# Hot/cold token embedding, causal attention and a top-2 mixture-of-experts layer

A Trainium2 kernel in raw Bass, and a series of changes to it. Each change is traced through the code, then its result is given.

Five engine programs run side by side and meet only through counting semaphores, many of which are first raised by HEAD = 16. The first phase counts the hot token ids with matmuls, looks up a hot or cold row for each of 16 token tiles, gathers the rows, projects the cold ones, normalises, and stores the sums from hot_all to h_dram. In passes 7 to 13 of that phase's tile loop the first projection pieces pass one by one through PSUM bank 7, and those of q and k are split into high and low parts, which DMAs stack into q_stack[0] and k_stack[0]. Attention then runs eight units of 32 steps, in which scores, row minima, exp, turned probabilities and head sums are pipelined over the engines. The attention buffers reuse the bytes that `tok_ctx.close()` frees, so semaphores and the placement of the buffers keep them off embedding data still being read; the expert layer follows.

## The inputs

The reference program's inputs, by name, type and shape:

~~~text
x: int32 [2, 1024]
L0_tok_hot_token_ids: int32 [8000]
L0_tok_hot_emb_w: float32 [8000, 512]
L0_tok_cold_emb_w: float32 [24000, 128]
L0_tok_proj_w: float32 [512, 128]
L0_attn_w_project: float32 [1536, 512]
L0_attn_w_out: float32 [512, 512]
L0_ffn_Wr: float32 [16, 512]
L0_ffn_bias: float32 [16]
L0_ffn_Wg: float32 [16, 512, 256]
L0_ffn_Wu: float32 [16, 512, 256]
L0_ffn_Wd: float32 [16, 256, 512]
L0_ffn_sWg: float32 [512, 256]
L0_ffn_sWu: float32 [512, 256]
L0_ffn_sWd: float32 [256, 512]
~~~

## The kernel

This version passes the check below. Parts that the changes do not touch are left out, as marked.

~~~python
from contextlib import ExitStack
import concourse.bass as bass
from concourse import mybir
F32 = mybir.dt.float32
F32R = mybir.dt.float32r
BF16 = mybir.dt.bfloat16
I32 = mybir.dt.int32
U32 = mybir.dt.uint32
ALU = mybir.AluOpType
ACT = mybir.ActivationFunctionType
AX = mybir.AxisListType
P = 128
VOCAB, NUM_HOT, NUM_COLD = 32000, 8000, 24000
BATCH, SEQ, D = 2, 1024, 512
T = BATCH * SEQ
NT = T // P
KC = D // P
LATENT = 128
HEADS, HD = 16, 32
GROUPS, GH = HEADS // 4, 4
ATT_SCALE = float(HD) ** -0.5
QT = SEQ // P
LN_EPS = 1e-5
E, TOPK, FF = 16, 2, 256
W_EPS = 1e-9
HI = VOCAB // 256
HOT_P, HOT_C = 125, 64
SKIP = 100000.0
TILES = TOPK * T // P + E - 1
WRING = 4
LAG = 1
EARLY_LOOKS = 12
FIRST_FILL = {7: 0, 8: 2, 9: 4, 11: 1, 12: 3, 13: 5}
SPLIT0 = 5
SLOT_RING = 6
SLOT0 = 6
PSLOTS = 2
GATHER_AHEAD = 4
ZERO_PARTS = 4
class Chain:
    def __init__(self, eng, sem, start=0):
        self.eng, self.sem, self.n = eng, sem, start
# ... lines 43 to 46 left out
def build(nc, a, out):
    ctx = ExitStack()
    with ctx:
        def sb(name, shape, dt=F32, where=ctx):
            return where.enter_context(nc.sbuf_tensor(name, shape, dt))
        def sem(name):
            return ctx.enter_context(nc.semaphore(name))
# ... lines 54 to 59 left out
        half_neg = sb("half_neg", [P, 1])
        iota_e = sb("iota_e", [P, E])
        iota_p128 = sb("iota_p128", [P, T // P])
        iota_j = sb("iota_j", [P, TILES])
        iota_f = sb("iota_f", [P, P])
        tok_no1 = sb("tok_no1", [P, NT])
        upto_e = sb("upto_e", [P, E, E])
        psum = ctx.enter_context(nc.psum_tensor("psum", [P, 8, 512], F32))
        def bank(i, n=1):
            return psum[:, i:i + n, :].rearrange("p a n -> p (a n)")
        xn2_dram = nc.dram_tensor("xn2_scratch", [T, D], F32, kind="Internal").ap()
        h_dram = nc.dram_tensor("h_scratch", [T, D], F32, kind="Internal").ap()
        xnT = sb("xnT", [P, KC, T])
        tok_ctx = ExitStack()
        tk = lambda name, shape, dt=F32: sb(name, shape, dt, tok_ctx)
        oh_hi = tk("oh_hi", [HOT_P, HOT_C, HI], BF16)
        oh_hi_row = tk("oh_hi_row", [HOT_P, HOT_C, HI], BF16)
        oh_lo = tk("oh_lo", [HOT_P, HOT_C, 256], BF16)
        tk("stack_room", [P, HOT_C * 256 - HOT_C * 2], BF16)
        row_over_chunk = tk("row_over_chunk", [HOT_P, HOT_C])
        hot_ids = tk("hot_ids", [HOT_P, HOT_C], I32)
        tok_ids = tk("tok_ids", [P, NT], I32)
        hot_f = tk("hot_f", [HOT_P, HOT_C])
        hot_wrap = tk("hot_wrap", [HOT_P, HOT_C])
        hot_hi = tk("hot_hi", [HOT_P, HOT_C])
        hot_lo = tk("hot_lo", [HOT_P, HOT_C])
        hot_i = tk("hot_i", [HOT_P, 2, HOT_C], I32)
        row64 = tk("row64", [HOT_P, 1])
        chunk1 = tk("chunk1", [HOT_P, HOT_C])
        tok_f = tk("tok_f", [P, NT])
        tok_wrap = tk("tok_wrap", [P, NT])
        tok_i = tk("tok_i", [P, 3, NT], I32)
        tok_hi = tk("tok_hi", [P, NT])
        tok_lo = tk("tok_lo", [P, NT])
        seen = tk("seen", [HI, 256])
        seen_n = tk("seen_n", [HI, 1])
        seen_b = tk("seen_b", [HI, 1], BF16)
        rank_i = tk("rank_i", [HI, 3, 256], I32)
        tab_a = tk("tab_a", [HI, 512], BF16)
        tab_b = tk("tab_b", [HI, 256], BF16)
        tab_c = tk("tab_c", [HI, 1], BF16)
        tok_oh = tk("tok_oh", [P, NT, HI], BF16)
        tok_ohT = tk("tok_ohT", [HI, NT, P], BF16)
        prod = tk("prod", [P, 2, 2, 256])
        below = tk("below", [P, NT])
        hot_no = tk("hot_no", [P, NT])
        tmp_a = tk("tmp_a", [P, NT])
        tmp_b = tk("tmp_b", [P, NT])
        hot_row = tk("hot_row", [P, NT], I32)
        cold_row = tk("cold_row", [P, NT], I32)
        projT = tk("projT", [LATENT, D])
        hot_all = tk("hot_all", [P, NT, D])
        cold_all = tk("cold_all", [P, NT, LATENT])
        hot_vec = [hot_all[:, i, :] for i in range(NT)]
        cold_lat = [cold_all[:, i, :] for i in range(NT)]
        cold_T = tk("cold_T", [P, 2, P])
        stats = tk("stats", [P, 2, 6])
        mv = tk("mv", [P, 2, 2])
        rstd = tk("rstd", [P, 2])
        xn = tk("xn", [P, 2, D])
        tok_ctx.close()
        attnT = sb("attnT", [P, GROUPS * T])
        att_ctx = ExitStack()
        ak = lambda name, shape, dt=F32: sb(name, shape, dt, att_ctx)
        w_unit = ak("w_unit", [P, KC, 3 * P])
        full = ak("full", [P, 2, 512])
        part_hi = ak("part_hi", [P, 2, SEQ], F32R)
        part_lo = ak("part_lo", [P, 2, SEQ], F32R)
        q_stack, k_stack, v_unit = [], [], []
        for b in range(BATCH):
# ... lines 130 to 252 left out
        s_fill = sem("projection_ready")
        s_fact = sem("projection_copied_by_act")
        s_fdve = sem("projection_copied_by_dve")
        s_hi = sem("high_parts_ready")
        s_lo = sem("low_parts_ready")
        s_stack = [sem(f"stacks_loaded{b}") for b in range(BATCH)]
        s_S = sem("scores_ready")
        s_M = sem("row_max_ready")
        s_E = sem("probs_ready")
        s_T = sem("probs_turned")
        s_Ca = sem("probsT_copied_by_act")
        s_Cd = sem("probsT_copied_by_dve")
        s_Zr = sem("z_reciprocal_ready")
        s_Z = sem("z_inverse_ready")
        s_PV = sem("heads_summed")
        s_ZR = sem("z_rows_ready")
        s_AT = sem("attnT_ready")
        s_in = sem("ids_loaded")
# ... lines 271 to 297 left out
        s_h = sem("h_ready")
        s_hst = sem("h_stored")
        s_var = sem("variance_ready")
        s_rstd = sem("rstd_ready")
# ... lines 302 to 305 left out
        BATCHES = 4
        PER = NT // BATCHES
        HEAD = 16
        STACKED = 16 * 8 * GH
        STEPS = QT * GH
        FILLS = 6
        def turned_banks(i):
            return 1 if i < 4 else 2
        def copier(i, h, k):
            return "dve" if k else "act"
        banks = [(i, h, k) for i in range(QT) for h in range(GH) for k in range(turned_banks(i))]
        UB = len(banks)
        UCOPY = {e: sum(copier(*x) == e for x in banks) for e in ("act", "dve")}
        def bank_no(i, h, k):
            return banks.index((i, h, k))
        def copies(e, upto):
            return sum(copier(*x) == e for x in banks[:upto])
        def wait_bank_free(pe, u, n):
# ... lines 324 to 326 left out
            e = copier(*x)
            pe.wait_ge(s_Ca if e == "act" else s_Cd, HEAD + v * UCOPY[e] + copies(e, m % UB + 1))
        def load_w(sp, g):
            sp.dma_start(w_unit[:, :, :], a["wqkv"][g] if isinstance(g, int) else
                         a["wqkv"][bass.ds(g, 1), :, :, :].rearrange("o p k n -> (o p) k n")).then_inc(s_w, 16)
        def stack(sp, u, b, sides=(0, 1), first=False):
            if not first:
                sp.wait_ge(s_S, HEAD + (u - 1) * STEPS)
            for side in sides:
                st = (q_stack, k_stack)[side][b]
                sp.wait_ge(s_lo, HEAD + (3 + side if first else 4 * u + 2 * side + 2))
                for r in range(4):
                    low = r % 2 if side == 0 else r // 2
                    src = part_lo if low else part_hi
                    for h in range(GH):
                        sp.dma_start(st[32 * r:32 * r + 32, h, :].bitcast(F32),
                                     src[32 * h:32 * h + 32, side, :].bitcast(F32)).then_inc(s_stack[b], 16)
        def att_sp(sp):
            def group(g, last):
                stack(sp, 2 * g + 1, 1)
                if not last:
                    sp.wait_ge(s_fill, HEAD + 2 * FILLS * (g + 1))
                    load_w(sp, g + 1)
                    stack(sp, 2 * g + 2, 0)
            with sp.Fori(0, GROUPS - 1) as g:
                group(g, False)
            group(GROUPS - 1, True)
        def look_bank(c):
            return bank(4 if c % 2 == 0 else 5 if c < EARLY_LOOKS else 7)
        def passed(pool):
            pool.sem_inc(s_passed, 1)
        def split_part(pool, u, b, side, half, loaded):
            c = slice(half * 512, half * 512 + 512)
            pool.wait_ge(s_fact if side == 0 else s_fdve, HEAD + 3 * u + half + 1)
            if loaded is not None:
                pool.wait_ge(s_stack[1 - b], loaded)
            passed(pool)
            pool.tensor_copy(part_hi[:, side, c], full[:, side, :]).then_inc(s_hi, 1)
            pool.wait_ge(s_hi, HEAD + 4 * u + 2 * side + half + 1)
            pool.tensor_tensor(part_lo[:, side, c], full[:, side, :],
                               part_hi[:, side, c].bitcast(F32), ALU.subtract).then_inc(s_lo, 1)
        def att_pool(pool):
            def split(u, b, loaded):
                for side in range(2):
                    for half in range(2):
                        split_part(pool, u, b, side, half, loaded)
            def group(g, last):
                split(2 * g + 1, 1, STACKED * (g + 1))
                if not last:
                    split(2 * g + 2, 0, STACKED * (g + 1))
            with pool.Fori(0, GROUPS - 1) as g:
                group(g, False)
            group(GROUPS - 1, True)
        def fill_evac(eng, who, u, f, b):
            src = bank(7)
            n = HEAD + FILLS * u + f + 1
            if f in (0, 1) and who == "act":
                eng.wait_ge(s_fill, n)
                eng.wait_ge(s_lo, HEAD + 4 * u + (f if f else -2))
                eng.activation(full[:, 0, :], src, ACT.Copy, scale=-ATT_SCALE).then_inc(s_fact, 1)
            if f in (2, 3) and who == "dve":
                eng.wait_ge(s_fill, n)
                eng.wait_ge(s_lo, HEAD + 4 * u + (3 if f == 3 else 0))
                eng.tensor_copy(full[:, 1, :], src).then_inc(s_fdve, 1)
            if f in (4, 5) and who == ("act", "dve")[f - 4]:
# ... lines 392 to 394 left out
                if who == "act":
                    eng.copy(dst, src).then_inc(s_fact, 1)
                else:
                    eng.tensor_copy(dst, src).then_inc(s_fdve, 1)
        def first_high(act, c):
            f = FIRST_FILL[c]
            n = list(FIRST_FILL.values()).index(f)
            side, half = f // 2, f % 2
            cols = slice(half * 512, half * 512 + 512)
            act.wait_ge(s_fill, HEAD + n + 1)
            if side == 0:
                act.activation(part_hi[:, 0, cols], bank(7), ACT.Copy, scale=-ATT_SCALE).then_inc(s_hi, 1)
            elif side == 1:
                act.copy(part_hi[:, 1, cols], bank(7)).then_inc(s_hi, 1)
            elif half == 0:
                act.copy(v_unit[0][:, 0:4, :].rearrange("p a n -> p (a n)"), bank(7)).then_inc(s_fact, 1)
        def first_low(dve, c):
            f = FIRST_FILL[c]
            n = list(FIRST_FILL.values()).index(f)
            side, half = f // 2, f % 2
            cols = slice(half * 512, half * 512 + 512)
            if side < 2:
                dve.wait_ge(s_hi, HEAD + 2 * half + side + 1)
                if side == 0:
                    dve.scalar_tensor_tensor(out=part_lo[:, 0, cols], in0=bank(7), scalar=-ATT_SCALE,
                                             in1=part_hi[:, 0, cols].bitcast(F32), op0=ALU.mult,
                                             op1=ALU.subtract).then_inc(s_lo, 1)
                else:
                    dve.tensor_tensor(part_lo[:, 1, cols], bank(7), part_hi[:, 1, cols].bitcast(F32),
                                      ALU.subtract).then_inc(s_lo, 1)
            elif half == 1:
                dve.wait_ge(s_fill, HEAD + n + 1)
                dve.tensor_copy(v_unit[0][:, 4:8, :].rearrange("p a n -> p (a n)"), bank(7)).then_inc(s_fdve, 1)
        def first_piece(pe, c):
# ... lines 429 to 433 left out
            elif f == 1:
                pe.wait_ge(s_fact, HEAD + 3)
            else:
                pe.wait_ge(s_lo, HEAD + {2: 1, 4: 2, 3: 3, 5: 4}[f])
            for k in range(KC):
                fill_products(pe, 0, f, k)
# ... lines 440 to 458 left out
        def att_pe(pe):
            def scores(u, b, n):
                i, h = n // GH, n % GH
                pe.wait_ge(s_E, HEAD + u * STEPS + n - 1)
                dst = bank(2 * (n % 2), 2)
                qs = q_stack[b][:, h, i * P:(i + 1) * P]
# ... lines 465 to 468 left out
            def turn(u, n):
                i, h = n // GH, n % GH
                pe.wait_ge(s_E, HEAD + u * STEPS + n + 1)
                for k in range(turned_banks(i)):
                    m = bank_no(i, h, k)
# ... lines 474 to 507 left out
            def first_scores(u, b, g):
                pe.wait_ge(s_stack[b], STACKED * (g + 1))
                pe.wait_ge(s_fact, HEAD + 3 * u + 3)
                pe.wait_ge(s_fdve, HEAD + 3 * u + 3)
                scores(u, b, 0)
# ... lines 513 to 521 left out
        def copy_turned(eng, who, u, n):
            i, h = n // GH, n % GH
            for k in range(turned_banks(i)):
# ... lines 525 to 531 left out
                if who == "act":
                    eng.copy(dst, src).then_inc(s_Ca, 1)
                else:
                    eng.tensor_copy(dst, src).then_inc(s_Cd, 1)
        def att_act(act):
            def exp(u, n):
                i, h = n // GH, n % GH
                act.wait_ge(s_M, HEAD + u * STEPS + n + 1)
                if n >= 2:
                    j, k = (n - 2) // GH, (n - 2) % GH
                    act.wait_ge(s_T, HEAD + u * UB + bank_no(j, k, turned_banks(j) - 1) + 1)
                else:
                    act.wait_ge(s_T, HEAD + u * UB - (2 if n == 0 else 0))
                act.wait_ge(s_Z, HEAD + u * QT + i - 1)
                act.activation(probs[n % PSLOTS][:, 0:(i + 1) * P], bank(2 * (n % 2), 2)[:, 0:(i + 1) * P], ACT.Exp,
                               bias=nmax[:, n % 4:n % 4 + 1], scale=-1.0,
                               accum_out=z_sum[:, i % 2, h:h + 1]).then_inc(s_E, 1)
            def z_row(u, i):
                act.wait_ge(s_PV, HEAD + u * QT + i + 1)
                act.wait_ge(s_AT, HEAD + u * QT + i - 1)
                act.copy(z_rows[:, i % 2, :], bank(6)[:, P:2 * P]).then_inc(s_ZR, 1)
            def unit(u, b, prev, nxt):
                for n in range(STEPS):
                    if n >= 2:
                        copy_turned(act, "act", u, n - 2)
                    elif prev:
                        copy_turned(act, "act", u - 1, STEPS + n - 2)
                    exp(u, n)
                    if nxt and (n - 2) % 5 == 4 % 5 and 0 <= (n - 2) // 5 - 0 < FILLS:
                        fill_evac(act, "act", u + 1, (n - 2) // 5 - 0, 1 - b)
                    if n % GH == 3:
                        if n > GH:
                            z_row(u, n // GH - 1)
                        elif prev:
                            z_row(u - 1, QT - 1)
            unit(0, 0, False, True)
            with act.Fori(0, GROUPS - 1) as g:
                unit(2 * g + 1, 1, True, True)
                unit(2 * g + 2, 0, True, True)
            last = 2 * GROUPS - 1
            unit(last, 1, True, False)
            for n in (STEPS - 2, STEPS - 1):
                copy_turned(act, "act", last, n)
            z_row(last, QT - 1)
        def att_dve(dve):
            def row_max(u, n):
                i = n // GH
                dve.wait_ge(s_S, HEAD + u * STEPS + n + 1)
                dve.wait_ge(s_E, HEAD + u * STEPS + n - 3)
                dve.sem_inc(s_dpassed, 1)
                row = bank(2 * (n % 2), 2)[:, 0:(i + 1) * P]
                dve.tensor_tensor_reduce(out=row, in0=row, in1=mask_row[:, (QT - 1 - i) * P:QT * P], scale=1.0,
                                         scalar=3.0e38, op0=ALU.add, op1=ALU.min,
                                         accum_out=nmax[:, n % 4:n % 4 + 1]).then_inc(s_M, 1)
            def z_invert(u, i):
                dve.wait_ge(s_E, HEAD + u * STEPS + GH * i + GH)
                dve.wait_ge(s_PV, HEAD + u * QT + i - 1)
                dve.reciprocal(z_rec[:, i % 2, :], z_sum[:, i % 2, :]).then_inc(s_Zr, 1)
                dve.wait_ge(s_Zr, HEAD + u * QT + i + 1)
                dve.tensor_copy(z_inv[:, i % 2, :, :],
                                z_rec[:, i % 2, :].unsqueeze(2).to_broadcast([P, GH, HD])).then_inc(s_Z, 1)
            def normalize(u, b, i, g):
                dve.wait_ge(s_ZR, HEAD + u * QT + i + 1)
                dst = attnT[:, bass.ds(g * T + (b * SEQ + i * P), P)]
                dve.tensor_tensor(dst, bank(6)[:, 0:P], z_rows[:, i % 2, :], ALU.mult).then_inc(s_AT, 1)
            def unit(u, b, g, pg, nxt):
                for n in range(STEPS):
                    row_max(u, n)
                    if nxt and (n - 2) % 5 == 4 % 5 and 0 <= (n - 2) // 5 - 0 < FILLS:
                        fill_evac(dve, "dve", u + 1, (n - 2) // 5 - 0, 1 - b)
                    if n >= 2:
                        copy_turned(dve, "dve", u, n - 2)
                    elif pg is not None:
                        copy_turned(dve, "dve", u - 1, STEPS + n - 2)
                    if n % GH == 0:
                        if n:
                            z_invert(u, n // GH - 1)
                        elif pg is not None:
                            z_invert(u - 1, QT - 1)
                    if n % GH == 3:
                        if n > GH:
                            normalize(u, b, n // GH - 1, g)
                        elif pg is not None:
                            normalize(u - 1, 1 - b, QT - 1, pg)
            unit(0, 0, 0, None, True)
            with dve.Fori(0, GROUPS - 1) as g:
                unit(2 * g + 1, 1, g, g, True)
                unit(2 * g + 2, 0, g + 1, g, True)
            last = 2 * GROUPS - 1
            unit(last, 1, GROUPS - 1, GROUPS - 1, False)
            for n in (STEPS - 2, STEPS - 1):
                copy_turned(dve, "dve", last, n)
            z_invert(last, QT - 1)
            normalize(last, 1, QT - 1, GROUPS - 1)
        def inv_std(pool, c):
            pool.wait_ge(s_var, c + 1)
            if c >= 2:
                pool.wait_ge(s_xn, c - 1)
            pool.tensor_tensor(rstd[:, c % 2:c % 2 + 1], mv[:, c % 2, 1:2], half_neg[:, :],
                               ALU.pow).then_inc(s_rstd, 1)
        ATT_DONE = HEAD + 2 * GROUPS * QT
        LAST = TILES - 1
        SHARED = NT
        PLANNED = 5
        def attn_tile(c):
            return attnT[:, :].rearrange("p (g t) -> p g t", g=GROUPS)[:, :, c * P:(c + 1) * P]
        def moe_sp(sp):
            units = 2 * GROUPS
            sp.wait_ge(s_hst, 16 * NT)
            sp.wait_ge(s_fill, HEAD + FILLS * units)
            sp.wait_ge(s_stack[1], STACKED * GROUPS)
            sp.wait_ge(s_fact, HEAD + FILLS // 2 * units)
            sp.wait_ge(s_fdve, HEAD + FILLS // 2 * units)
            sp.wait_ge(s_S, HEAD + STEPS * (units - 1))
            sp.wait_ge(s_PV, HEAD + QT * (units - 1))
            sp.dma_start(wo[:, :, :], a["woT"]).then_inc(s_wo, 16)
            for c in range(NT):
                if c == NT - KC:
                    sp.wait_ge(s_wolo, KC)
                sp.dma_start(acc[:, c, :], h_dram[c * P:(c + 1) * P, :]).then_inc(s_hl[c], 16)
            sp.dma_start(wr[:, :, :], a["wrT"]).then_inc(s_rtw, 16)
            sp.dma_start(bias[:, :], a["bias"]).then_inc(s_rtw, 16)
            sp.wait_ge(s_AT, ATT_DONE)
            sp.dma_start(ws_full[:, 0:KC, :], a["sgu"]).then_inc(s_sw, 16)
            sp.dma_start(ws_full[:, KC:KC + 2, :], a["sd"]).then_inc(s_sw, 16)
            for c in range(NT):
                sp.wait_ge(s_xn2, c + 1)
                sp.dma_start(xn2_dram[c * P:(c + 1) * P, :], xn2[:, c % 2, :]).then_inc(s_xst[c % 2], 16)
            def load(e, s):
                src_gu = a["wgu"][bass.ds(e, 1), :, :, :].rearrange("o p k n -> (o p) k n")
                src_dn = a["wd"][bass.ds(e, 1), :, :, :].rearrange("o p k n -> (o p) k n")
                sp.dma_start(w_gu[:, s, :, :], src_gu).then_inc(s_wl[s], 16)
                sp.dma_start(w_dn[:, s, :, :], src_dn).then_inc(s_wl[s], 16)
            def ready(m, s):
                sp.wait_ge(s_wl[s], 32 * (m + 1))
                sp.sem_inc(s_wr, 1)
            def store(c):
                sp.wait_ge(s_acc, c + 1)
                sp.dma_start(out[c * P:(c + 1) * P, :], acc[:, c, :]).then_inc(s_out, 16)
            sp.wait_ge(s_op, NT)
            sp.wait_ge(s_wslo, NT)
            for s in range(WRING):
                load(s, s)
            for s in range(WRING):
                ready(0, s)
            for c in range(NT):
                store(c)
            sp.dma_start(out[T:T + P, :], acc[:, 0, :]).then_inc(s_pad, 16)
            sp.wait_ge(s_plan, PLANNED)
            with sp.Fori(1, E // WRING) as m:
                for s in range(WRING):
                    done = sp.value_load(tiles_to_i[0:1, bass.ds(WRING * m + (s - WRING), 1)], min_val=0,
                                         max_val=TILES)
                    sp.wait_ge(s_y, done + SHARED)
                    load(WRING * m + s, s)
                    ready(m, s)
            sp.wait_ge(s_yadd, 16 * TILES)
        def moe_pool(pool):
# ... lines 690 to 695 left out
            def split_weights(c):
                w = (KC + 2) * D // NT
                part = lambda x: x.rearrange("p k n -> p (k n)")[:, c * w:(c + 1) * w]
                if c == 0:
                    pool.wait_ge(s_sw, 32)
                pool.tensor_copy(part(ws_hi[:, :, :]), part(ws_full[:, 0:KC + 2, :])).then_inc(s_wshi, 1)
                pool.wait_ge(s_wshi, c + 1)
                pool.tensor_tensor(part(ws_lo[:, :, :]), part(ws_full[:, 0:KC + 2, :]),
                                   part(ws_hi[:, :, :]).bitcast(F32), ALU.subtract).then_inc(s_wslo, 1)
            def split_rows(c):
                s = c % 2
# ... lines 707 to 849 left out
            def over_e(x, tiles=NT):
                return x.unsqueeze(2).to_broadcast([P, tiles, E])
            def half_tiles(q):
                return slice(q * (NT // 2), (q + 1) * (NT // 2))
# ... lines 854 to 964 left out
            def shared_add(c):
                dve.wait_ge(s_y, c + 1)
                dve.tensor_tensor(acc[:, c, :], acc[:, c, :], bank(6 + c % 2), ALU.add).then_inc(s_acc, 1)
# ... lines 968 to 1011 left out
        def moe_pe(pe):
# ... lines 1013 to 1123 left out
            def routed(m, s, before, after):
                n = SHARED + 2 * m + s
                e = pe.value_load(tile_e_i[0:1, bass.ds(2 * m + s, 1)], min_val=0, max_val=E - 1)
                half = pe.snap(e % WRING)
                half_before = expert_half(2 * m + (s - 1)) if before else None
                pe.wait_ge(s_wr, e + 1)
                pe.wait_ge(s_xC2, 2 * m + (s + 1))
                lhs = lambda k: x_T[:, s, k * P:(k + 1) * P]
                rhs = lambda k: w_gu[:, bass.ds(half, 1), k, :].rearrange("p o n -> p (o n)")
                gate_up(n, s, 0, 2, lhs, rhs)
                turn_gated(n - 1, 1 - s)
# ... lines 1135 to 1141 left out
            def expert_half(j):
                e = pe.value_load(tile_e_i[0:1, bass.ds(j, 1)], min_val=0, max_val=E - 1)
                return pe.snap(e % WRING)
            def down_of(n, p, j, half):
                pe.wait_ge(s_gC, n + 1)
                if isinstance(j, int) and j < 2:
# ... lines 1148 to 1150 left out
                for k in range(2):
                    mm = pe.matmul(bank(6 + p), gated_T[:, p, k * P:(k + 1) * P],
                                   w_dn[:, bass.ds(half, 1), k, :].rearrange("p o n -> p (o n)"), start=(k == 0),
                                   stop=(k == 1))
                mm.then_inc(s_y, 1)
# ... lines 1156 to 1168 left out
        def _(sp):
            sp.dma_start(hot_ids[:, :], a["hot_ids"]).then_inc(s_in, 16)
            sp.dma_start(tok_ids[:, :], a["tok_ids"]).then_inc(s_tok, 16)
            sp.dma_start(projT[:, :], a["projT"]).then_inc(s_proj, 16)
            sp.wait_ge(s_zeros, 1)
            per = NT // ZERO_PARTS
            for k in range(ZERO_PARTS):
                sp.dma_start(hot_all[:, k * per:(k + 1) * per, :],
                             xn[:, 0, :].unsqueeze(1).to_broadcast([P, per, D])).then_inc(s_zero, 16)
            sp.dma_start(cold_all[:, :, :],
                         xn[:, 0, 0:LATENT].unsqueeze(1).to_broadcast([P, NT, LATENT])).then_inc(s_zero, 16)
            sp.wait_ge(s_table, 1)
            load_w(sp, 0)
            for c in range(NT):
                sp.wait_ge(s_h, c + 1)
                sp.dma_start(h_dram[c * P:(c + 1) * P, :], hot_vec[c][:, :]).then_inc(s_hst, 16)
                if c == NT - 4:
                    stack(sp, 0, 0, (0,), first=True)
            sp.wait_ge(s_hst, 16 * NT)
            att_sp(sp)
            moe_sp(sp)
        @block.gpsimd
        def _(pool):
            pool.memset(xn[:, 0, :], 0.0).then_inc(s_zeros, 1)
            for m, v in ((ident, 0.0), (ident_bf, 0.0), (tri_bf, 1.0), (mask_row, 0.0)):
                pool.memset(m[:, :], v).then_inc(s_pool, 1)
            pool.memset(ones_bf[:, :], 1.0).then_inc(s_const, 1)
            pool.memset(half_neg[:, :], -0.5).then_inc(s_const, 1)
            pool.iota(iota_bf[:, :], pattern=[[1, 256]], base=0, channel_multiplier=0,
                      allow_small_or_imprecise_dtypes=True).then_inc(s_const, 1)
            pool.iota(row64[:, :], pattern=[[0, 1]], base=0, channel_multiplier=HOT_C,
                      allow_small_or_imprecise_dtypes=True).then_inc(s_const, 1)
            pool.iota(chunk1[:, :], pattern=[[1, HOT_C]], base=1, channel_multiplier=0,
                      allow_small_or_imprecise_dtypes=True).then_inc(s_const, 1)
            for m, pattern, base, rows in (
                    (iota_e, [[1, E]], 0, 0), (iota_p128, [[P, T // P]], 0, 0), (iota_j, [[1, TILES]], 0, 0),
                    (iota_f, [[1, P]], 0, 0), (tok_no1, [[P, NT]], 1, 1)):
                pool.iota(m[:, :], pattern=pattern, base=base, channel_multiplier=rows,
                          allow_small_or_imprecise_dtypes=True).then_inc(s_moec, 1)
            pool.memset(upto_e[:, :, :], 1.0).then_inc(s_moec, 1)
            pool.wait_ge(s_moec, 6)
            pool.affine_select(out=upto_e[:, :, :], in_=upto_e[:, :, :], compare_op=ALU.is_ge, fill=0.0, base=0,
                               pattern=[[1, E], [-1, E]], channel_multiplier=0).then_inc(s_moec, 1)
            pool.wait_ge(s_pool, 4)
            for m in (ident, ident_bf):
                pool.affine_select(out=m[:, :], in_=m[:, :], compare_op=ALU.not_equal, fill=1.0, base=0,
                                   pattern=[[-1, P]], channel_multiplier=1).then_inc(s_const, 1)
            pool.affine_select(out=tri_bf[:, :], in_=tri_bf[:, :], compare_op=ALU.is_gt, fill=0.0, base=0,
                               pattern=[[1, P]], channel_multiplier=-1).then_inc(s_const, 1)
            own = mask_row[:, (QT - 1) * P:QT * P]
            pool.affine_select(out=own, in_=own, compare_op=ALU.is_ge, fill=1e9, base=0,
                               pattern=[[-1, P]], channel_multiplier=1).then_inc(s_const, 1)
            pool.wait_ge(s_zero, 16 * (ZERO_PARTS + 1))
            for c in range(NT):
                pool.wait_ge(s_rows, c // PER + 1)
                pool.indirect_dma_start(
                    out=cold_lat[c][:, :], out_offset=None, in_=a["cold_emb"],
                    in_offset=bass.IndirectOffsetOnAxis(ap=cold_row[:, c:c + 1], axis=0),
                    bounds_check=NUM_COLD - 1, oob_is_err=False).then_inc(s_coldg[c], 16)
                pool.indirect_dma_start(
                    out=hot_vec[c][:, :], out_offset=None, in_=a["hot_emb"],
                    in_offset=bass.IndirectOffsetOnAxis(ap=hot_row[:, c:c + 1], axis=0),
                    bounds_check=NUM_HOT - 1, oob_is_err=False).then_inc(s_hotg[c], 16)
                if c >= LAG + 1:
                    inv_std(pool, c - LAG - 1)
            for c in range(NT - LAG - 1, NT):
                inv_std(pool, c)
            att_pool(pool)
            moe_pool(pool)
        @block.scalar
        def _(act):
            for s in (s_E, s_Ca, s_fact, s_ZR, s_hi):
                act.sem_inc(s, HEAD)
            act.sem_inc(s_fact, 2)
            act.wait_ge(s_const, 9)
            act.wait_ge(s_ratio, 1)
            for c in range(HOT_C):
                act.wait_ge(s_ohhi, c + 1)
                act.activation(oh_hi_row[:, c, :], oh_hi[:, c, :], ACT.Copy,
                               scale=row_over_chunk[:, c:c + 1]).then_inc(s_row, 1)
            for k in range(2):
                act.wait_ge(s_tohT, k + 1)
                act.copy(tok_ohT[:, 8 * k:8 * k + 8, :].rearrange("p a n -> p (a n)"),
                         bank(2 + k).bitcast(BF16)[0:HI, :]).then_inc(s_tohC, 1)
            for c in range(NT + 3):
                if c < NT:
                    act.wait_ge(s_coldT, c + 1)
                    if c >= 2:
                        act.wait_ge(s_cvec, c - 1)
                    act.copy(cold_T[:, c % 2, :], bank(6 if c % 2 else 0)[:, 0:P]).then_inc(s_coldC, 1)
                if c >= 3:
                    t = c - 3
                    act.wait_ge(s_xT, t + 1)
                    act.copy(xnT[:, :, t * P:(t + 1) * P],
                             bank(2 + t % 2).rearrange("p (k n) -> p k n", k=KC)).then_inc(s_xC, 1)
                if c in FIRST_FILL:
                    first_high(act, c)
                if c == 14:
                    stack(act, 0, 0, (1,), first=True)
            act.wait_ge(s_hst, 16 * NT)
            att_act(act)
            moe_act(act)
        @block.vector
        def _(dve):
            for s in (s_M, s_Cd, s_Zr, s_Z, s_AT, s_fdve, s_lo):
                dve.sem_inc(s, HEAD)
            dve.sem_inc(s_fdve, 2)
            step = Chain(dve, s_dve)
            dve.wait_ge(s_const, 5)
            step(dve.reciprocal(row_over_chunk[:, :], chunk1[:, :]))
            dve.tensor_scalar(row_over_chunk[:, :], row_over_chunk[:, :], row64[:, :], None,
                              ALU.mult).then_inc(s_ratio, 1)
            dve.wait_ge(s_in, 16)
            def split_ids(raw, f, wrap, ints, hi, lo, clamp):
                step(dve.tensor_copy(f[:, :], raw[:, :]))
                step(dve.tensor_scalar(wrap[:, :], f[:, :], 0.0, float(VOCAB), ALU.is_lt, ALU.mult))
                step(dve.tensor_tensor(f[:, :], f[:, :], wrap[:, :], ALU.add))
                if clamp:
# ... lines 1287 to 1292 left out
            split_ids(hot_ids, hot_f, hot_wrap, hot_i, hot_hi, hot_lo, False)
            for c in range(HOT_C):
                dve.tensor_scalar(oh_hi[:, c, :], iota_bf[0:HOT_P, 0:HI], hot_hi[:, c:c + 1], float(c + 1),
                                  ALU.is_equal, ALU.mult).then_inc(s_ohhi, 1)
# ... lines 1297 to 1307 left out
            step(dve.tensor_reduce(seen_n[:, :], seen[:, :], AX.X, ALU.add))
            dve.tensor_copy(seen_b[:, :], seen_n[:, :]).then_inc(s_seen, 1)
            step(dve.tensor_scalar(tab_a[:, 256:512], tb[0:HI, 256:512], float(HOT_C * (HOT_P - 1)), None, ALU.min))
            step(dve.tensor_scalar(tab_b[:, :], tb[0:HI, 0:256], float(HOT_C), None, ALU.min))
            dve.wait_ge(s_base, 1)
            step(dve.tensor_copy(rank_i[:, 0, 0:1], bank(1)[0:HI, 0:1]))
            step(dve.tensor_scalar(rank_i[:, 1, 0:1], rank_i[:, 0, 0:1], 127, None, ALU.bitwise_and))
            step(dve.tensor_scalar(rank_i[:, 2, 0:1], rank_i[:, 0, 0:1], ~127, None, ALU.bitwise_and))
            step(dve.tensor_copy(tab_c[:, :], rank_i[:, 2, 0:1]))
            step(dve.tensor_tensor(seen[:, 0:1], seen[:, 0:1], rank_i[:, 1, 0:1], ALU.add))
            dve.tensor_copy(tab_a[:, 0:256], seen[:, :]).then_inc(s_tab, 1)
            def look_up(c):
                s = c % 2
                if c >= 2:
                    dve.wait_ge(s_looked, 2 * (c - 1))
                dve.wait_ge(s_look, c + 1)
                for part, test, total in ((0, ALU.is_le, below), (1, ALU.is_equal, hot_no)):
                    dve.scalar_tensor_tensor(out=prod[:, s, part, :], in0=iota_bf[:, :], scalar=tok_lo[:, c:c + 1],
                                             in1=look_bank(c)[:, 256 * part:256 * part + 256], op0=test,
                                             op1=ALU.mult, accum_out=total[:, c:c + 1]).then_inc(s_looked, 1)
            def row_numbers(k):
                r = slice(k * PER, (k + 1) * PER)
                dve.wait_ge(s_looked, 2 * (k + 1) * PER)
                step(dve.tensor_scalar(tmp_a[:, r], hot_no[:, r], 0.0, SKIP, ALU.is_equal, ALU.mult))
                step(dve.tensor_tensor(tmp_a[:, r], tmp_a[:, r], hot_no[:, r], ALU.add))
                dve.tensor_scalar(hot_row[:, r], tmp_a[:, r], -1.0, None, ALU.add).then_inc(s_dve, 1)
                step.n += 1
                step(dve.tensor_tensor(tmp_b[:, r], tok_f[:, r], below[:, r], ALU.subtract))
                step(dve.tensor_scalar(tmp_b[:, r], tmp_b[:, r], 0.0, float(NUM_COLD - 1), ALU.max, ALU.min))
                step(dve.tensor_scalar(tmp_a[:, r], hot_no[:, r], 0.0, SKIP, ALU.is_gt, ALU.mult))
                dve.tensor_tensor(cold_row[:, r], tmp_a[:, r], tmp_b[:, r], ALU.add).then_inc(s_rows, 1)
            def embed(c):
                s = c % 2
                dve.wait_ge(s_cvec, c + 1)
                dve.wait_ge(s_hotg[c], 16)
                hv = hot_vec[c]
                dve.tensor_tensor(hv[:, :], hv[:, :], bank(5 if s else 1), ALU.add).then_inc(s_h, 1)
                dve.wait_ge(s_h, c + 1)
                step(dve.bn_stats(stats[:, s, :], hv[:, :]))
                step(dve.bn_aggr(mv[:, s, :], stats[:, s, :]))
                dve.tensor_scalar(mv[:, s, 1:2], mv[:, s, 1:2], LN_EPS, None, ALU.add).then_inc(s_var, 1)
            def norm(c):
                s = c % 2
                dve.wait_ge(s_rstd, c + 1)
                if c >= 2:
                    dve.wait_ge(s_xT, c - 1)
                dve.tensor_scalar(xn[:, s, :], hot_vec[c][:, :], mv[:, s, 0:1], rstd[:, s:s + 1],
                                  ALU.subtract, ALU.mult).then_inc(s_xn, 1)
            for k in range(EARLY_LOOKS // PER):
                for c in range(k * PER, (k + 1) * PER):
                    look_up(c)
                row_numbers(k)
            for c in range(NT + 1):
                if c - 1 in FIRST_FILL:
                    first_low(dve, c - 1)
                if c < NT:
                    embed(c)
                if c >= 1:
                    norm(c - 1)
                if 1 <= c <= NT - EARLY_LOOKS:
                    look_up(EARLY_LOOKS + c - 1)
                if c == NT - EARLY_LOOKS:
                    row_numbers(BATCHES - 1)
            dve.wait_ge(s_hst, 16 * NT)
            att_dve(dve)
            moe_dve(dve)
        @block.tensor
        def _(pe):
            for s in (s_S, s_T, s_fill, s_PV):
                pe.sem_inc(s, HEAD)
            pe.wait_ge(s_const, 9)
            for c in range(HOT_C):
                pe.wait_ge(s_ohlo, c + 1)
                pe.matmul(bank(0)[0:HI, 0:256], oh_hi[:, c, :], oh_lo[:, c, :],
                          start=(c == 0), stop=(c == HOT_C - 1), skip_group_check=True)
                pe.wait_ge(s_row, c + 1)
                mm = pe.matmul(bank(0)[0:HI, 256:512], oh_hi_row[:, c, :], oh_lo[:, c, :],
                               start=False, stop=(c == HOT_C - 1), skip_group_check=True)
            mm.then_inc(s_table, 1)
            for k in range(2):
                pe.wait_ge(s_toh, 8 * k + 8)
                for c in range(8):
# ... lines 1390 to 1397 left out
            def look(c):
                if c >= 2:
                    pe.wait_ge(s_looked, 2 * (c - 1))
                b = look_bank(c)
                oh = tok_ohT[:, c, :]
                pe.matmul(b, oh, tab_a[:, :], start=True, stop=False, skip_group_check=True)
                pe.matmul(b[:, 256:512], oh, tab_b[:, :], start=False, stop=False, skip_group_check=True)
                pe.matmul(b[:, 0:1], oh, tab_c[:, :], start=False, stop=True,
                          skip_group_check=True).then_inc(s_look, 1)
            for c in range(EARLY_LOOKS):
                look(c)
            pe.wait_ge(s_proj, 16)
            for c in range(NT + 3):
# ... lines 1411 to 1416 left out
                if 1 <= c <= NT:
                    t = c - 1
                    pe.wait_ge(s_coldC, t + 1)
                    if t == 1:
                        pe.wait_ge(s_looked, 2 * EARLY_LOOKS)
                    if t >= 2:
                        pe.wait_ge(s_h, t - 1)
                    pe.matmul(bank(5 if t % 2 else 1), cold_T[:, t % 2, :], projT[:, :], start=True,
                              stop=True).then_inc(s_cvec, 1)
                if c >= 3:
# ... lines 1427 to 1433 left out
                    mm.then_inc(s_xT, 1)
                if 1 <= c <= NT - EARLY_LOOKS:
                    look(EARLY_LOOKS + c - 1)
                if c in FIRST_FILL:
                    first_piece(pe, c)
            pe.wait_ge(s_xC, NT)
            att_pe(pe)
            moe_pe(pe)
def layouts(f):
    import numpy as np
    c = np.ascontiguousarray
    def gate_up(wg, wu):
        return c(np.concatenate([wg, wu], -1).reshape(-1, KC, P, D).transpose(0, 2, 1, 3))
    def down(wd):
        return c(wd.reshape(-1, FF // P, P, D).transpose(0, 2, 1, 3))
    return {
        "tok_ids": c(f["x"].reshape(NT, P).T),
        "hot_ids": c(f["L0_tok_hot_token_ids"].reshape(HOT_P, HOT_C)),
        "hot_emb": c(f["L0_tok_hot_emb_w"]),
        "cold_emb": c(f["L0_tok_cold_emb_w"]),
# ... lines 1454 to 1464 left out
def kernel(**inputs):
# ... lines 1466 to 1470 left out
    for name, x in layouts({k: np.asarray(v) for k, v in inputs.items()}).items():
        arrays[f"in_{name}"] = x
        aps[name] = nc.dram_tensor(f"in_{name}", x.shape, mybir.dt.from_np(x.dtype), kind="ExternalInput").ap()
    out = nc.dram_tensor("out_0", (T + P, D), F32, kind="ExternalOutput").ap()
# ... lines 1475 to 1478 left out
~~~

## The check

Each version is built for the chip and then run in the instruction-level simulator with its race detector on. The run must end, and the outputs must be finite and agree with the reference within bounds. A version can fail by a data race (a PSUM bank conflict among them), a semaphore race, a deadlock, NaN or inf, wrong values, a read of memory that it has not written, or a refusal by the build. The simulator fills memory that was never written with NaN and refuses most reads of bytes that still belong to an earlier tile.

## Change 1, to the kernel above

~~~diff
--- before.py
+++ after.py
@@ -1189,6 +1189,8 @@
             moe_sp(sp)
         @block.gpsimd
         def _(pool):
+            for s in (s_lo, s_hi):
+                pool.sem_inc(s, HEAD)
             pool.memset(xn[:, 0, :], 0.0).then_inc(s_zeros, 1)
             for m, v in ((ident, 0.0), (ident_bf, 0.0), (tri_bf, 1.0), (mask_row, 0.0)):
                 pool.memset(m[:, :], v).then_inc(s_pool, 1)
@@ -1233,13 +1235,15 @@
                     inv_std(pool, c - LAG - 1)
             for c in range(NT - LAG - 1, NT):
                 inv_std(pool, c)
+                if c < NT - 1:
+                    half = c - NT + LAG + 1
+                    split_part(pool, 0, 0, half // 2, half % 2, None)
             att_pool(pool)
             moe_pool(pool)
         @block.scalar
         def _(act):
-            for s in (s_E, s_Ca, s_fact, s_ZR, s_hi):
+            for s in (s_E, s_Ca, s_fact, s_ZR):
                 act.sem_inc(s, HEAD)
-            act.sem_inc(s_fact, 2)
             act.wait_ge(s_const, 9)
             act.wait_ge(s_ratio, 1)
             for c in range(HOT_C):
~~~

The change raises s_lo and s_hi by HEAD on the pool engine, drops the scalar engine's increments of s_hi by HEAD and s_fact by 2, and adds one split_part call for unit 0 between the last two inv_std calls. Two things are to be checked: whether s_fact reaches the HEAD + 3 that first_piece awaits, and whether each wait on s_lo still stands for the part_lo writes it names.

`act.sem_inc(s, HEAD)` leaves s_fact at 16, and the only increment ahead of att_act is first_high's for f = 4, at c = 9, giving 17. For f = 1, at c = 11, first_piece awaits HEAD + 3 = 19. The tensor engine would park there, and the scalar engine on the s_fill of that same piece.

For s_lo, the vector engine's opening loop still adds HEAD, and the pool engine now adds HEAD as well: 32 before any part_lo exists. At c = 8, f = 2, first_piece awaits HEAD + 1 = 17, the increment by which first_low reports that it has finished with piece 0 in bank(7). That wait is already met.

At c = 7 first_high reads bank(7) once s_fill is 17. Pass 8 of the tensor engine awaits s_coldC >= 8, which the scalar engine raises before it calls first_high. The f = 2 matmuls can thus write bank 7 during that read, a collision by the Trainium skill's PSUM page, three passes before the s_fact stall.

Verdict: it fails with a data race.

Result: the version failed with a data race.

~~~text
PsumBankConflict: PSUM bank conflict (core 0): Activation READ(psum) and the earlier PE WRITE(psum) both use PSUM bank 7, partitions 0-31, and nothing orders them: the earlier instruction is PE instruction #242 and engine Activation is only synchronized with PE instructions through #232. Two engines may not access one 2048-byte PSUM bank within the same 32-partition quadrant at the same time, reads included and whether or not their bytes overlap (here partitions 0-127 on PE and 0-127 on Activation): the bank is one single-ported RAM per partition and the hardware does not arbitrate. On trn2 the NEFF runs to completion and NRT reports TRAINIUM_NC_ERROR_TYPE_PSUM_COLLISION (NRT_EXEC_COMPLETED_WITH_ERR, code 1004), a colliding read can return corrupted data and a colliding Activation or DVE write is mostly dropped; measured for every pairing of a PE write, an Activation read or write and a DVE read or write in one block, clean across quadrants and across banks. Order the two with a semaphore wait, or put them on different banks. (neuron-cc's scheduler fences such pairs, in a pass concourse does not run; Tile serializes the accesses to each PSUM bank.)
[cut]
~~~

## Change 2, to the kernel above

~~~diff
--- before.py
+++ after.py
@@ -75,7 +75,6 @@
         oh_hi = tk("oh_hi", [HOT_P, HOT_C, HI], BF16)
         oh_hi_row = tk("oh_hi_row", [HOT_P, HOT_C, HI], BF16)
         oh_lo = tk("oh_lo", [HOT_P, HOT_C, 256], BF16)
-        tk("stack_room", [P, HOT_C * 256 - HOT_C * 2], BF16)
         row_over_chunk = tk("row_over_chunk", [HOT_P, HOT_C])
         hot_ids = tk("hot_ids", [HOT_P, HOT_C], I32)
         tok_ids = tk("tok_ids", [P, NT], I32)
@@ -108,6 +107,7 @@
         hot_row = tk("hot_row", [P, NT], I32)
         cold_row = tk("cold_row", [P, NT], I32)
         projT = tk("projT", [LATENT, D])
+        tk("stack_room", [P, HOT_C * 256 - HOT_C * 2], BF16)
         hot_all = tk("hot_all", [P, NT, D])
         cold_all = tk("cold_all", [P, NT, LATENT])
         hot_vec = [hot_all[:, i, :] for i in range(NT)]
@@ -1184,7 +1184,6 @@
                 sp.dma_start(h_dram[c * P:(c + 1) * P, :], hot_vec[c][:, :]).then_inc(s_hst, 16)
                 if c == NT - 4:
                     stack(sp, 0, 0, (0,), first=True)
-            sp.wait_ge(s_hst, 16 * NT)
             att_sp(sp)
             moe_sp(sp)
         @block.gpsimd
@@ -1265,7 +1264,6 @@
                     first_high(act, c)
                 if c == 14:
                     stack(act, 0, 0, (1,), first=True)
-            act.wait_ge(s_hst, 16 * NT)
             att_act(act)
             moe_act(act)
         @block.vector
@@ -1368,7 +1366,6 @@
                     look_up(EARLY_LOOKS + c - 1)
                 if c == NT - EARLY_LOOKS:
                     row_numbers(BATCHES - 1)
-            dve.wait_ge(s_hst, 16 * NT)
             att_dve(dve)
             moe_dve(dve)
         @block.tensor
~~~

The change allocates stack_room after projT instead of after oh_lo and removes the waits on s_hst before att_sp, att_act and att_dve. Two things are to be checked: whether projT and the other moved buffers have had their last reads before stack writes q_stack[0] and k_stack[0], and whether every store from hot_vec has finished reading before attention writes reach the bytes of hot_all.

Measured from the start of the freed space, oh_hi, oh_hi_row and oh_lo take 64,768 bytes, and the small buffers then put projT near 85,800. For attention, attnT to part_lo take 59,392 bytes; batch 0's two 16,384-byte stacks and v_unit[0] run on to 96,256. projT now lies under k_stack[0]. Its readers are the matmuls t = 0 to 15 that raise s_cvec. At c = 14 the scalar engine awaits s_cvec >= 13, s_xT >= 12 and, inside `stack(act, 0, 0, (1,), first=True)`, s_lo >= HEAD + 4, which first_low raises before embed(13). The twelfth s_xT comes from tensor pass 14, which holds t = 13. Matmul t = 14 awaits s_coldC >= 15, raised in this same scalar pass, and no wait brings back its completion. The DMA can overwrite projT under that read.

hot_all has not moved, and no wait before attention counts stores 13 to 15: a second fault. It is met later, because first_scores needs s_stack[0] from these DMAs.

Verdict: it fails with a data race.

Result: the version failed with a data race.

~~~text
RaceCondition: Single-core race (core 0)
WRITE(k_stack0) without proper synchronization with prior op READ(projT) which is PE instruction #320, but this WRITE is only synchronized with PE instructions through #318. The current op is SDMA packets on HWDGE queue of Activation (qActDynamicHW) engines 0,1,2,3,4,5,6,7,8,9,10,11,12,13,14,15 (#1 on engine 0).
Prior Instruction I-6709 :  PE Matmult wait:S[h_ready]>=13 out=[dt.float32@psum_set+512:[[4096, 128], [1, 512]]] in=[dt.float32@projT_set:[[512, 128], [1, 512]], dt.float32@cold_T_set:[[256, 128], [1, 128]]] start_tensor_calc=True stop_tensor_calc=True tile_size=(128, 128) tile_position=(0, 0)  update:S[cold_projected]++1
[cut]
~~~

## Change 3, to the kernel above

This one passes the check and is taken as given; a later change starts from it.

~~~diff
--- before.py
+++ after.py
@@ -1184,7 +1184,6 @@
                 sp.dma_start(h_dram[c * P:(c + 1) * P, :], hot_vec[c][:, :]).then_inc(s_hst, 16)
                 if c == NT - 4:
                     stack(sp, 0, 0, (0,), first=True)
-            sp.wait_ge(s_hst, 16 * NT)
             att_sp(sp)
             moe_sp(sp)
         @block.gpsimd
@@ -1368,7 +1367,6 @@
                     look_up(EARLY_LOOKS + c - 1)
                 if c == NT - EARLY_LOOKS:
                     row_numbers(BATCHES - 1)
-            dve.wait_ge(s_hst, 16 * NT)
             att_dve(dve)
             moe_dve(dve)
         @block.tensor
~~~

## Change 4, on top of change 3

~~~diff
--- before.py
+++ after.py
@@ -75,7 +75,6 @@
         oh_hi = tk("oh_hi", [HOT_P, HOT_C, HI], BF16)
         oh_hi_row = tk("oh_hi_row", [HOT_P, HOT_C, HI], BF16)
         oh_lo = tk("oh_lo", [HOT_P, HOT_C, 256], BF16)
-        tk("stack_room", [P, HOT_C * 256 - HOT_C * 2], BF16)
         row_over_chunk = tk("row_over_chunk", [HOT_P, HOT_C])
         hot_ids = tk("hot_ids", [HOT_P, HOT_C], I32)
         tok_ids = tk("tok_ids", [P, NT], I32)
@@ -108,6 +107,7 @@
         hot_row = tk("hot_row", [P, NT], I32)
         cold_row = tk("cold_row", [P, NT], I32)
         projT = tk("projT", [LATENT, D])
+        tk("stack_room", [P, HOT_C * 256 - HOT_C * 2], BF16)
         hot_all = tk("hot_all", [P, NT, D])
         cold_all = tk("cold_all", [P, NT, LATENT])
         hot_vec = [hot_all[:, i, :] for i in range(NT)]
@@ -1184,6 +1184,7 @@
                 sp.dma_start(h_dram[c * P:(c + 1) * P, :], hot_vec[c][:, :]).then_inc(s_hst, 16)
                 if c == NT - 4:
                     stack(sp, 0, 0, (0,), first=True)
+            sp.wait_ge(s_hst, 16 * NT)
             att_sp(sp)
             moe_sp(sp)
         @block.gpsimd
@@ -1264,7 +1265,6 @@
                     first_high(act, c)
                 if c == 14:
                     stack(act, 0, 0, (1,), first=True)
-            act.wait_ge(s_hst, 16 * NT)
             att_act(act)
             moe_act(act)
         @block.vector
~~~

The change allocates stack_room after projT, restores the wait on s_hst before att_sp and removes the one before att_act. Two things are to be checked: whether the exp writes to probs are ordered after the stores to h_dram have read hot_all, and whether the last matmul that reads projT is ordered before the first stack calls write bytes that projT now occupies.

In unit 0, exp awaits s_M, s_T and s_Z, raised by the vector and tensor engines, and scores start after `pe.wait_ge(s_stack[b], STACKED * (g + 1))`. The q-side loads in that count are issued on SP at c == NT - 4, behind stores 0 to 12 on one queue, so their completion shows that those stores have finished reading. Stores 13 to 15 are issued afterwards, and the restored wait holds back SP alone. Writes of att_act to the bytes of those tiles are unordered.

A fault comes before that, since scores need the stacks loaded. Without the room ahead of it, projT starts near byte 85,800 of the freed space, while batch 0's stacks and v_unit[0] span 59,392 to 96,256. The last two projT matmuls are t = 14 and t = 15, in tensor passes 15 and 16. At c = 14 the scalar engine awaits s_cvec >= 13 and s_xT >= 12, which reach pass 14 and t = 13, then issues its k_stack[0] DMAs. Matmul t = 14 may still be reading projT.

Verdict: it fails with a data race.

Result: the version failed with a data race.

~~~text
RaceCondition: Single-core race (core 0)
WRITE(k_stack0) without proper synchronization with prior op READ(projT) which is PE instruction #320, but this WRITE is only synchronized with PE instructions through #318. The current op is SDMA packets on HWDGE queue of Activation (qActDynamicHW) engines 0,1,2,3,4,5,6,7,8,9,10,11,12,13,14,15 (#1 on engine 0).
Prior Instruction I-6710 :  PE Matmult wait:S[h_ready]>=13 out=[dt.float32@psum_set+512:[[4096, 128], [1, 512]]] in=[dt.float32@projT_set:[[512, 128], [1, 512]], dt.float32@cold_T_set:[[256, 128], [1, 128]]] start_tensor_calc=True stop_tensor_calc=True tile_size=(128, 128) tile_position=(0, 0)  update:S[cold_projected]++1
[cut]
~~~

## Change 5, to the kernel above

~~~diff
--- before.py
+++ after.py
@@ -1323,7 +1323,7 @@
                 dve.wait_ge(s_look, c + 1)
                 for part, test, total in ((0, ALU.is_le, below), (1, ALU.is_equal, hot_no)):
                     dve.scalar_tensor_tensor(out=prod[:, s, part, :], in0=iota_bf[:, :], scalar=tok_lo[:, c:c + 1],
-                                             in1=look_bank(c)[:, 256 * part:256 * part + 256], op0=test,
+                                             in1=bank(4 + s)[:, 256 * part:256 * part + 256], op0=test,
                                              op1=ALU.mult, accum_out=total[:, c:c + 1]).then_inc(s_looked, 1)
             def row_numbers(k):
                 r = slice(k * PER, (k + 1) * PER)
@@ -1353,13 +1353,11 @@
                     dve.wait_ge(s_xT, c - 1)
                 dve.tensor_scalar(xn[:, s, :], hot_vec[c][:, :], mv[:, s, 0:1], rstd[:, s:s + 1],
                                   ALU.subtract, ALU.mult).then_inc(s_xn, 1)
-            for k in range(EARLY_LOOKS // PER):
+            for k in range(BATCHES):
                 for c in range(k * PER, (k + 1) * PER):
                     look_up(c)
                 row_numbers(k)
             for c in range(NT + 1):
-                if c - 1 in FIRST_FILL:
-                    first_low(dve, c - 1)
                 if c < NT:
                     embed(c)
                 if c >= 1:
~~~

The change makes look_up read bank(4 + s), runs look_up and row_numbers for all BATCHES before the embed loop, and drops the vector engine's calls of first_low. Two things are to be checked: whether look can raise s_look for every tile that look_up awaits before the first embed raises s_h, and whether part_lo is written and s_lo reaches the counts that first_piece and stack await.

The early loop raises s_look to 12; looks 12 to 15 follow in tensor passes c = 1 to 4. look_up now runs for all 16 tiles before embed(0). Passes 1 and 2 bring s_look to 14, and look_up(14) awaits 15, from look(14) in pass 3. The pool engine issues gathers 0, 1 and 2, then `inv_std(pool, c - LAG - 1)` awaits s_var >= 1, which embed(0) raises. Gather 3 is therefore not issued, s_coldg[3] stays 0, and pass 3 lacks cold_lat[3], whose turned form the scalar engine awaits as s_coldT >= 4. The same pass also holds `pe.wait_ge(s_h, t - 1)` with t = 2, again from embed(0), ahead of look(14). Vector waits for tensor, tensor for pool, pool for vector: a deadlock.

Two more faults lie in the diff. look_up(13) reads bank 5 while look_bank(13) is bank 7. Without first_low, part_lo goes unwritten and s_lo stays at 16, short of the 17 that first_piece awaits at c = 8; the circle closes in pass 3, before that.

Verdict: it deadlocks.

Result: the version deadlocked.

~~~text
DeadlockException: Deadlock detected!
simulate(): machine quiescent with 8 timeline(s) still parked — deadlock:
  Core 0: PE waits for PL, PL waits for DVE, DVE waits for PE.
  The program has branches, so an instruction said to be still to come may never run.
  Core 0: PE is stuck at I-6511 (EventSemaphore, just before kernel.py:1413): cold_gathered3 (Sem230) is 0 and must be >= 16. PL I-575 (DMACopy, kernel.py:1224) would add 16, but comes 2 instructions after I-571, where PL is stuck.
  Core 0: PL is stuck at I-571 (TensorTensor, kernel.py:630): variance_ready (Sem248) is 0 and must be >= 1. DVE I-3860 (TensorScalarPtr, kernel.py:1348) would add 1, but comes 16 instructions after I-3833, where DVE is stuck; 15 more instructions would add to it.
[cut]
~~~
